# A change to a kernel

A Trainium2 kernel in raw Bass. Each change is traced through the code before it is run; then its result is given, and at the end why.

## The inputs

From the reference program:

~~~python
kernel_name = 'mk_dlrm_tower_d1_rec_r8_059f27'
~~~

The reference program's inputs, by name, type and shape:

~~~text
dense_ctx: float32 [2048, 16]
ids: int32 [2048, 26]
tbl_0: float32 [12500, 32]
tbl_1: float32 [1000, 32]
tbl_2: float32 [1250, 32]
tbl_3: float32 [1250, 32]
tbl_4: float32 [1250, 32]
tbl_5: float32 [1000, 32]
tbl_6: float32 [12500, 32]
tbl_7: float32 [1250, 32]
tbl_8: float32 [12500, 32]
tbl_9: float32 [1250, 32]
tbl_10: float32 [12500, 32]
tbl_11: float32 [12500, 32]
tbl_12: float32 [12500, 32]
tbl_13: float32 [125000, 32]
tbl_14: float32 [12500, 32]
tbl_15: float32 [125000, 32]
tbl_16: float32 [1000, 32]
tbl_17: float32 [12500, 32]
tbl_18: float32 [125000, 32]
tbl_19: float32 [12500, 32]
tbl_20: float32 [125000, 32]
tbl_21: float32 [1250, 32]
tbl_22: float32 [1250, 32]
tbl_23: float32 [125000, 32]
tbl_24: float32 [1250, 32]
tbl_25: float32 [1250, 32]
W_top1: float32 [272, 512]
b_top1: float32 [512]
W_top2: float32 [512, 256]
b_top2: float32 [256]
W_top3: float32 [256, 1]
L0_rec_W1: float32 [128, 26, 26]
L0_rec_b1: float32 [128]
L0_rec_W2: float32 [128, 128, 26]
L0_rec_b2: float32 [128]
~~~

## The kernel

This version passes the check below. Lines that stand in the diff are not repeated here, as marked.

~~~python
from contextlib import ExitStack
import concourse.bass as bass
from concourse import mybir
F32 = mybir.dt.float32
I32 = mybir.dt.int32
U32 = mybir.dt.uint32
ALU = mybir.AluOpType
ACT = mybir.ActivationFunctionType
P = 128
F = 26
K = 32
Q4 = P // K
NB = 2048
BLK = 2 * P
BLOCKS = NB // BLK
# ... lines 16 to 71 stand in the diff
        def sb(name, shape, dt=F32):
            return ctx.enter_context(nc.sbuf_tensor(name + "_sb", shape, dt))
# ... lines 74 to 89 stand in the diff
        GA = sb("gram_ab", [P, 2, BLK])
        w1_sb = sb("w1", [P, F, F])
        w1s = sb("w1_sym", [P, V1W])
        w2_sb = sb("w2", [P, F, H])
        scale_sb = sb("scale", [P, NS])
# ... lines 95 to 103 stand in the diff
        wt2_sb = sb("w_top2", [P, D1 // P, D2])
        bt2_sb = sb("b_top2", [P, D2 // P])
        wt3_sb = sb("w_top3", [P, D2 // P])
# ... lines 107 to 120 stand in the diff
        s_bk = sem("cin_bias_ready")
# ... lines 122 to 174 stand in the diff
            with pool.Fori(0, BLOCKS) as g:
                for u in range(2):
                    pool.wait_ge(s_et[u], g + FREE)
                    pool.tensor_copy(idx[u][:], idx_all[:, 2 * g + u, :]).then_inc(s_idx[u], 1)
                    pool.wait_ge(s_idx[u], g + 1)
                    pool.nop(nofuse=True)
                    for f in range(F):
                        pool.indirect_dma_start(
                            out=E[u][:, f * K:(f + 1) * K], out_offset=None, in_=tables[f],
                            in_offset=bass.IndirectOffsetOnAxis(ap=idx[u][:, f:f + 1].bitcast(U32), axis=0),
# ... lines 185 to 204 stand in the diff
                for s in range(4 * i, min(4 * i + 4, NS)):
# ... lines 206 to 370 stand in the diff
                dve.tensor_tensor(V[:, 4 * i:4 * i + n, :],
# ... lines 372 to 401 stand in the diff
    from concourse import mybir
    from concourse.bass_utils import run_bass_kernel_spmd as run
    nc = bacc.Bacc("TRN2", target_bir_lowering=False, num_devices=1)
    arrays = {}
    def given(name, a):
        arrays[name] = np.ascontiguousarray(a)
        return nc.dram_tensor(name, arrays[name].shape, mybir.dt.from_np(arrays[name].dtype),
                              kind="ExternalInput").ap()
    args = [
        given("ids", inputs["ids"]),
        [given(f"tbl_{f}", inputs[f"tbl_{f}"]) for f in range(F)],
        given("dense_t", np.asarray(inputs["dense_ctx"]).T),
        given("w1", inputs["L0_rec_W1"]),
        given("w2t", np.asarray(inputs["L0_rec_W2"]).transpose(1, 2, 0)),
        given("b1", np.asarray(inputs["L0_rec_b1"]).reshape(H, 1)),
        given("b2", np.asarray(inputs["L0_rec_b2"]).reshape(H, 1)),
        given("w_top1_in", inputs["W_top1"]),
        given("b_top1_in", np.asarray(inputs["b_top1"]).reshape(D1 // P, P).T),
        given("w_top2_in", inputs["W_top2"]),
        given("b_top2_in", np.asarray(inputs["b_top2"]).reshape(D2 // P, P).T),
        given("w_top3_in", np.asarray(inputs["W_top3"]).reshape(D2 // P, P).T),
        given("weight_scale", weight_scale(np)),
        given("identity", np.eye(P, dtype=np.float32)),
    ]
    out = nc.dram_tensor("y_out", (NB, 1), F32, kind="ExternalOutput").ap()
    dlrm_program(nc, *args, out)
    return run(nc, [arrays], core_ids=[0]).results[0]["y_out"]
~~~

## The check

Each version is built for the chip and then run in the instruction-level simulator with its race detector on. The run must end, and the outputs must be finite and agree with the reference within bounds. A version can fail by a data race, a semaphore race, a deadlock, NaN or inf, wrong values, a read of memory that it has not written, or a refusal by the build. The simulator fills memory that was never written with NaN and refuses most reads of bytes that still belong to an earlier tile.

## Change 1, to the kernel above

~~~diff
--- before.py
+++ after.py
@@ -16,56 +16,67 @@
 OCT = 4
 H = 128
 D1, D2, DC = 512, 256, 16
-NA, NX = 13, 5
-NY = NA - 2
-J0 = NY
+P1, P2, C2, C1, S1, S2 = 0, 4, 8, 13, 15, 20
+NA = C1
 def triangle(lo, hi):
     return [(l, l + 1, l, hi) for l in range(lo, hi)]
-SEG_A = [(0, NX, NX, NY), (NY, NA, 0, NY), (NY, NY + 1, NY, NA), (NY + 1, NA, NY + 1, NA)]
-SEG_XY = triangle(0, NX) + triangle(NX, NY)
-SEG_B = triangle(NA, F)
 def place(segs, c):
     out = []
     for s in segs:
         out.append((c,) + s)
         c += (s[1] - s[0]) * (s[3] - s[2])
     return out, c
-PA, C_XY = place(SEG_A, F)
-PXY, C_B = place(SEG_XY, C_XY)
-PB, NQ = place(SEG_B, C_B)
-R0 = C_B
-R1 = NQ - C_XY
-N0 = F - J0 + 1
-N1 = F + 1
+SEG_A, C_S = place(triangle(C1, S1) + [(C1, S1, S1, F), (S1, S2, S2, F)], F)
+SEG_S, C_ONE = place(triangle(S1, S2) + triangle(S2, F), C_S)
+SEG_P, C_B = place(triangle(P1, P2) + triangle(P2, C2), C_ONE + 1)
+SEG_B, NQ = place([(P1, P2, P2, C2), (P1, C2, C2, C1)] + triangle(C2, C1), C_B)
+LO0, HI0 = NA, C_B
+LO1, HI1 = C_S, NQ
+R0, R1 = HI0 - LO0, HI1 - LO1
+N0 = 1 + S1
+N1 = F - C2 + 1
+NC = F + 2
 GJ = 9
-S_J0, S_U, S_G0, S_J1 = 0, F - J0, F - J0 + 1, F - J0 + 2
-S_G1, S_AB = S_J1 + F, S_J1 + F + 1
+S_G0 = 0
+S_J0 = 1
+S_J1 = S_J0 + S1
+S_G1 = S_J1 + F - C2
+S_AB = S_G1 + 1
 NS = S_AB + 2
-V1W = F * F + 2
+V1W = NA * F + (F - NA) ** 2 + 1
+assert R0 <= P and R1 <= P and N0 * Q4 * 8 <= 512 and N1 * Q4 * 4 <= 512 and V1W <= 512
 def weight_scale(np):
     pair = {}
-    for c, l0, l1, m0, m1 in PA + PXY + PB:
+    for c, l0, l1, m0, m1 in SEG_A + SEG_S + SEG_P + SEG_B:
         for l in range(l0, l1):
             for m in range(m0, m1):
-                pair[c + (l - l0) * (m1 - m0) + m - m0] = (min(l, m), max(l, m))
+                pair[c + (l - l0) * (m1 - m0) + m - m0] = (l, m)
     w = np.zeros((P, NS), np.float32)
     times = {1: 6, 2: 2, 3: 1}
-    for r in range(F, R0):
-        l, m = pair[r]
-        w[r, S_G0] = 0.5 if l == m else 1.0
-        for j in range(max(J0, m), F):
-            w[r, S_J0 + j - J0] = 1.0 / times[len({l, m, j})]
-    w[:F, S_U] = 1.0
-    for r in range(R1):
-        l, m = pair[C_XY + r]
-        if l >= NA:
-            w[r, S_G1] = 0.5 if l == m else 1.0
-        for j in range(F):
-            own = (j < NA or j >= m) if l >= NA else (j < NY and (j >= m or j < NX <= l))
-            if own:
-                w[r, S_J1 + j] = 1.0 / times[len({l, m, j})]
+    for c, (l, m) in pair.items():
+        once = {j: 1.0 / times[len({l, m, j})] for j in range(F)}
+        if LO0 <= c < HI0:
+            r = c - LO0
+            if l >= NA:
+                w[r, S_G0] = 0.5 if l == m else 1.0
+                js = [j for j in range(S1) if j < NA or j <= l]
+            else:
+                js = [j for j in range(C2) if j >= m or (j < P2 <= l)]
+            for j in js:
+                w[r, S_J0 + j] = once[j]
+        if LO1 <= c < HI1:
+            r = c - LO1
+            if l < NA:
+                w[r, S_G1] = 0.5 if l == m else 1.0
+                js = [j for j in range(C2, F) if j >= m]
+            else:
+                js = [j for j in range(S1, F) if j >= m or (j < S2 <= l)]
+            for j in js:
+                w[r, S_J1 + j - C2] = once[j]
+    w[C_ONE - LO0, S_J0:S_J0 + S1] = 1.0
+    w[C_ONE - LO1, S_J1 + S1 - C2:S_J1 + F - C2] = 1.0
     w[:GJ * NA, S_AB] = 1.0
-    w[:(F - NA - GJ) * NA, S_AB + 1] = 1.0
+    w[:(NA - GJ) * NA, S_AB + 1] = 1.0
     return w
 def dlrm_program(nc, ids, tables, dense_t, w1, w2t, b1, b2, wt1, bt1, wt2, bt2, wt3, scale, ident, out):
     with ExitStack() as ctx:
@@ -74,16 +85,18 @@
         def sem(name):
             return ctx.enter_context(nc.semaphore(name))
         bank = ctx.enter_context(nc.psum_tensor("bank", [P, 8, 512], F32))
-        shared = sb("shared", [P, max(F * V1W, (N0 + N1) * BLK + NS * H)])
+        T_BANK = (0, 1)
+        HALF_BANK = (2, 3)
+        Z_BANK = (7, 6)
+        T_W, V_W = (N0 + N1) * BLK, NS * H
+        shared = sb("shared", [P, max(F * V1W, T_W + V_W)])
         V1 = shared[:, 0:F * V1W].rearrange("p (j x) -> p j x", x=V1W)
-        V1p = V1[:, :, 0:F * F].rearrange("p j (l m) -> p j l m", m=F)
         T0 = shared[:, 0:N0 * BLK].rearrange("p (j b) -> p j b", b=BLK)
-        T1 = shared[:, N0 * BLK:(N0 + N1) * BLK].rearrange("p (j b) -> p j b", b=BLK)
-        V = shared[:, (N0 + N1) * BLK:(N0 + N1) * BLK + NS * H].rearrange("p (s h) -> p s h", h=H)
-        Qb = [sb(f"products{u}", [P, max(NQ * K, NS * P)]) for u in range(2)]
-        Q = [q[:, 0:NQ * K].rearrange("p (c b) -> p c b", b=K) for q in Qb]
-        SP = Qb[1][:, 0:NS * P].rearrange("p (s r) -> p s r", r=P)
-        BD = [sb(f"blockdiag{u}", [P, K, Q4, N1]) for u in range(2)]
+        T1 = shared[:, N0 * BLK:T_W].rearrange("p (j b) -> p j b", b=BLK)
+        V = shared[:, T_W:T_W + V_W].rearrange("p (s h) -> p s h", h=H)
+        Q = [sb(f"products{u}", [P, NQ, K]) for u in range(2)]
+        SP = Q[1][:].rearrange("p c b -> p (c b)")[:, 0:NS * P].rearrange("p (s r) -> p s r", r=P)
+        BD = [sb(f"blockdiag{u}", [P, K, Q4, NC]) for u in range(2)]
         E = [sb(f"embedding{u}", [P, F * K]) for u in range(2)]
         idx_all = sb("idx_all", [P, NB // P, F], I32)
         idx = [sb(f"idx{u}", [P, F], I32) for u in range(2)]
@@ -95,9 +108,7 @@
         ident_sb = sb("ident", [P, P])
         b_sb = sb("cin_bias", [P, 2])
         bk_sb = sb("cin_bias_k", [P, 2])
-        dense_y = sb("dense_and_y", [K + 1, NB])
-        dense_sb = dense_y[0:DC, :]
-        y_sb = dense_y[K:K + 1, :]
+        dense_sb = sb("dense", [DC, NB])
         wt1_sb = sb("w_top1", [P, 2, D1])
         wt1d_sb = sb("w_top1_dense", [DC, D1])
         bt1_sb = sb("b_top1", [P, D1 // P])
@@ -107,14 +118,17 @@
         z_sb = sb("z", [P, 2, BLK])
         h1_sb = sb("h1", [P, D1 // P, BLK])
         h2_sb = sb("h2", [P, D2 // P, BLK])
+        y_sb = sb("y", [1, BLK])
         s_ids = sem("ids_loaded")
-        s_wload = sem("cin_weights_loaded")
+        s_w1load = sem("w1_loaded")
+        s_w2load = [sem(f"w2_loaded{n}") for n in range(2)]
+        s_cload = sem("constants_loaded")
         s_tload = sem("top_weights_loaded")
-        s_zero = sem("zeroed")
+        s_zero = sem("blockdiag_zeroed")
+        s_ones = sem("blockdiag_ones")
         s_w1s = sem("w1_sym_ready")
         s_v1 = sem("v1_products_ready")
-        s_v1a = sem("v1_copied_by_act")
-        s_v1d = sem("v1_copied_by_dve")
+        s_v1c = [sem("v1_copied_by_act"), sem("v1_copied_by_dve")]
         s_add = sem("weight_sums_step")
         s_vt = sem("weights_transposed")
         s_v = sem("weights_scaled")
@@ -122,53 +136,57 @@
         s_idx = [sem(f"tile_indices_copied{u}") for u in range(2)]
         s_emb = [sem(f"embeddings_gathered{u}") for u in range(2)]
         s_et = [sem(f"embeddings_transposed{u}") for u in range(2)]
-        s_q = [sem(f"products_ready{u}") for u in range(2)]
-        s_bd = [sem(f"blockdiag_ready{u}") for u in range(2)]
+        s_q = [sem(f"tile_operands_ready{u}") for u in range(2)]
         s_p0 = sem("octet_rows0_ready")
-        s_p1 = [sem(f"octet_rows1_ready{u}") for u in range(2)]
+        s_p1 = [sem(f"half_rows1_ready{u}") for u in range(2)]
         s_e0 = [sem(f"rows0_copied{r}") for r in range(2)]
-        s_e1 = [sem(f"rows1_copied{r}") for r in range(2)]
+        s_e1 = [sem(f"rows1_copied{k}") for k in range(2)]
         s_gab = sem("gram_ab_moved")
-        s_z = sem("z_ready")
-        s_za = sem("z1_copied_by_act")
-        s_zd = sem("z2_copied_by_dve")
+        s_z2 = sem("z2_ready")
+        s_z1 = sem("z1_ready")
+        s_zc = sem("z_copied")
         s_h1 = sem("h1_ready")
-        s_h1a = sem("h1_copied_by_act")
-        s_h1d = sem("h1_copied_by_dve")
+        s_h1c = sem("h1_copied")
         s_h2 = sem("h2_ready")
-        s_h2a = sem("h2_copied_by_act")
-        s_h2d = sem("h2_copied_by_dve")
+        s_h2c = sem("h2_copied")
         s_y = sem("y_ready")
-        s_yd = sem("y_copied_by_dve")
+        s_yc = sem("y_copied")
         s_out = sem("y_stored")
         FREE = 1
         GATHERED = 16 * F
-        W_LOADS = 16 * 7
-        T_LOADS = 16 * 7
+        HALVES = 2 * OCT
         QUADS = -(-NS // 4)
+        M1, M2 = D1 // P, D2 // P
         block = ctx.enter_context(nc.Block())
         @block.sync
         def _(sp):
-            sp.dma_start(idx_all[:], ids.rearrange("(t p) f -> p t f", p=P)).then_inc(s_ids, 16)
-            for dst, src in ((w1_sb[:], w1), (w2_sb[:], w2t), (scale_sb[:], scale), (ident_sb[:], ident),
-                             (w1s[:, F * F:F * F + 1], b1), (b_sb[:, 0:1], b1), (b_sb[:, 1:2], b2)):
-                sp.dma_start(dst, src).then_inc(s_wload, 16)
-            for dst, src in ((dense_sb, dense_t),
+            sp.dma_start(w1_sb[:], w1).then_inc(s_w1load, 16)
+            sp.dma_start(w1s[:, V1W - 1:V1W], b1).then_inc(s_w1load, 16)
+            sp.dma_start(w2_sb[:, 0:6, :], w2t[:, 0:6, :]).then_inc(s_w2load[0], 16)
+            sp.dma_start(w2_sb[:, 6:F, :], w2t[:, 6:F, :]).then_inc(s_w2load[1], 16)
+            for dst, src in ((scale_sb[:], scale), (ident_sb[:], ident), (b_sb[:, 0:1], b1), (b_sb[:, 1:2], b2)):
+                sp.dma_start(dst, src).then_inc(s_cload, 16)
+            for dst, src in ((dense_sb[:], dense_t),
                              (wt1_sb[:], wt1[0:2 * H].rearrange("(c p) n -> p c n", p=P)),
                              (wt1d_sb[:], wt1[2 * H:2 * H + DC]),
                              (wt2_sb[:], wt2.rearrange("(c p) n -> p c n", p=P)),
                              (bt1_sb[:], bt1), (bt2_sb[:], bt2), (wt3_sb[:], wt3)):
                 sp.dma_start(dst, src).then_inc(s_tload, 16)
-            with sp.Fori(0, BLOCKS) as g:
+            def spread_gram(g):
                 for r in range(2):
                     sp.wait_ge(s_e0[r], OCT * (g + 1) + FREE)
-                sp.wait_ge(s_z, g + FREE)
-                for n in range(F - NA):
-                    r = n % GJ * NA
-                    sp.dma_start(GA[r:r + NA, n // GJ, :], T0[0:NA, NA - J0 + n, :]).then_inc(s_gab, 16)
-            sp.wait_ge(s_yd, BLOCKS)
-            sp.dma_start(out.rearrange("b o -> o b"), y_sb).then_inc(s_out, 16)
-            sp.wait_ge(s_out, 16)
+                for j in range(NA):
+                    r = j % GJ * NA
+                    sp.dma_start(GA[r:r + NA, j // GJ, :], T0[0:NA, 1 + j, :]).then_inc(s_gab, 16)
+            def store(g):
+                sp.wait_ge(s_yc, g + 1)
+                sp.dma_start(out.rearrange("(g b) o -> g o b", b=BLK)[g], y_sb[:]).then_inc(s_out, 16)
+            spread_gram(0)
+            with sp.Fori(1, BLOCKS) as g:
+                spread_gram(g)
+                store(g - 1)
+            store(BLOCKS - 1)
+            sp.wait_ge(s_out, 16 * (BLOCKS + FREE))
         @block.gpsimd
         def _(pool):
             pool.wait_ge(s_ids, 16)
@@ -185,20 +203,18 @@
                         ).then_inc(s_emb[u], 16)
         @block.tensor
         def _(pe):
-            pe.wait_ge(s_wload, W_LOADS)
+            pe.wait_ge(s_w1load, 32)
             pe.wait_ge(s_w1s, 1)
-            half = V1W // 2
             for j in range(F):
-                if j >= 4:
-                    pe.wait_ge((s_v1a, s_v1d)[j % 2], (j - 4) // 2 + 1)
-                b = j % 4 * 2
-                for n in range(2):
-                    mm = pe.matmul(bank[:, b + n, 0:half], w2_sb[:, j, :], w1s[:, n * half:(n + 1) * half],
-                                   start=True, stop=True)
-                mm.then_inc(s_v1, 1)
-            pe.wait_ge(s_v1a, F // 2)
-            pe.wait_ge(s_v1d, F // 2)
+                if j in (0, 6):
+                    pe.wait_ge(s_w2load[j // 6], 16)
+                if j >= 8:
+                    pe.wait_ge(s_v1c[j % 2], (j - 8) // 2 + 1)
+                pe.matmul(bank[:, j % 8, 0:V1W], w2_sb[:, j, :], w1s[:], start=True, stop=True).then_inc(s_v1, 1)
+            for k in range(2):
+                pe.wait_ge(s_v1c[k], F // 2)
             pe.wait_ge(s_add, 4)
+            pe.wait_ge(s_cload, 16 * 4)
             for i in range(QUADS):
                 if i >= 8:
                     pe.wait_ge(s_v, i - 7)
@@ -206,165 +222,219 @@
                     mm = pe.transpose(bank[:, i % 8, s % 4 * H:(s % 4 + 1) * H], SP[:, s, :], ident_sb[:])
                 mm.then_inc(s_vt, 1)
             pe.wait_ge(s_v, QUADS)
-            pe.wait_ge(s_tload, T_LOADS)
-            pe.sem_inc(s_z, FREE)
+            pe.sem_inc(s_z1, FREE)
             for u in range(2):
                 pe.sem_inc(s_p1[u], FREE)
-            with pe.Fori(0, BLOCKS) as g:
-                for u in range(2):
-                    pe.wait_ge(s_q[u], g + 1)
-                    pe.wait_ge(s_bd[u], g + 1)
-                    for o in range(OCT):
-                        r = o % 2
-                        pe.wait_ge(s_e0[r], OCT * g + 2 * u + o // 2 + FREE)
-                        for b in range(8):
-                            mm = pe.matmul(bank[0:R0, r, b * Q4 * N0:(b + 1) * Q4 * N0],
-                                           Q[u][:, 0:R0, 8 * o + b], BD[u][:, 8 * o + b, :, J0:N1],
-                                           start=True, stop=True)
-                        mm.then_inc(s_p0, 1)
-                        pe.wait_ge(s_e1[r], OCT * g + 2 * u + o // 2 + FREE)
-                        for b in range(8):
-                            mm = pe.matmul(bank[0:R1, 2 + 2 * r + b // 4, b % 4 * Q4 * N1:(b % 4 + 1) * Q4 * N1],
-                                           Q[u][:, C_XY:NQ, 8 * o + b], BD[u][:, 8 * o + b, :, :],
-                                           start=True, stop=True)
+            def tile_sums(g, u):
+                pe.wait_ge(s_q[u], g + 1)
+                for o in range(OCT):
+                    r = o % 2
+                    pe.wait_ge(s_e0[r], OCT * g + 2 * u + o // 2 + FREE)
+                    for b in range(8):
+                        mm = pe.matmul(bank[0:R0, T_BANK[r], b * Q4 * N0:(b + 1) * Q4 * N0],
+                                       Q[u][:, LO0:HI0, 8 * o + b], BD[u][:, 8 * o + b, :, 0:N0],
+                                       start=True, stop=True)
+                    mm.then_inc(s_p0, 1)
+                    for k in range(2):
+                        pe.wait_ge(s_e1[k], HALVES * g + OCT * u + o + FREE)
+                        for b in range(4):
+                            mm = pe.matmul(bank[0:R1, HALF_BANK[k], b * Q4 * N1:(b + 1) * Q4 * N1],
+                                           Q[u][:, LO1:HI1, 8 * o + 4 * k + b],
+                                           BD[u][:, 8 * o + 4 * k + b, :, NC - N1:NC], start=True, stop=True)
                         mm.then_inc(s_p1[u], 1)
+            def z_rows0(g):
                 for r in range(2):
                     pe.wait_ge(s_e0[r], OCT * (g + 1) + FREE)
-                    pe.wait_ge(s_e1[r], OCT * (g + 1) + FREE)
-                for s in range(N0):
-                    pe.matmul(bank[:, 6, 0:BLK], V[0:R0, S_J0 + s, :], T0[0:R0, s, :], start=(s == 0), stop=False)
-                for s in range(F):
-                    pe.matmul(bank[:, 6, 0:BLK], V[0:R1, S_J1 + s, :], T1[0:R1, s, :], start=False, stop=(s == F - 1))
-                pe.matmul(bank[:, 7, 0:BLK], V[0:R0, S_G0, :], T0[0:R0, N0 - 1, :], start=True, stop=False)
-                pe.matmul(bank[:, 7, 0:BLK], V[0:R1, S_G1, :], T1[0:R1, N1 - 1, :], start=False, stop=False)
-                pe.wait_ge(s_gab, 16 * (F - NA) * (g + 1))
-                for c, rows in enumerate((GJ * NA, (F - NA - GJ) * NA)):
-                    mm = pe.matmul(bank[:, 7, 0:BLK], V[0:rows, S_AB + c, :], GA[0:rows, c, :],
+                for s in range(1, N0):
+                    pe.matmul(bank[:, Z_BANK[1], 0:BLK], V[0:R0, s, :], T0[0:R0, s, :], start=(s == 1), stop=False)
+            def z_rest(g):
+                for k in range(2):
+                    pe.wait_ge(s_e1[k], HALVES * (g + 1) + FREE)
+                for s in range(N1 - 1):
+                    mm = pe.matmul(bank[:, Z_BANK[1], 0:BLK], V[0:R1, S_J1 + s, :], T1[0:R1, s, :],
+                                   start=False, stop=(s == N1 - 2))
+                mm.then_inc(s_z2, 1)
+                pe.matmul(bank[:, Z_BANK[0], 0:BLK], V[0:R0, S_G0, :], T0[0:R0, 0, :], start=True, stop=False)
+                pe.matmul(bank[:, Z_BANK[0], 0:BLK], V[0:R1, S_G1, :], T1[0:R1, N1 - 1, :], start=False, stop=False)
+                pe.wait_ge(s_gab, 16 * NA * (g + 1))
+                for c, rows in enumerate((GJ * NA, (NA - GJ) * NA)):
+                    mm = pe.matmul(bank[:, Z_BANK[0], 0:BLK], V[0:rows, S_AB + c, :], GA[0:rows, c, :],
                                    start=False, stop=(c == 1))
-                mm.then_inc(s_z, 1)
-                pe.wait_ge(s_za, g + 1)
-                pe.wait_ge(s_zd, g + 1)
-                for c in range(D1 // P):
+                mm.then_inc(s_z1, 1)
+            def top1(g):
+                pe.wait_ge(s_zc, 2 * (g + 1))
+                for c in range(M1):
                     n = slice(c * P, (c + 1) * P)
-                    pe.matmul(bank[:, 2 + c, 0:BLK], wt1d_sb[:, n], dense_sb[:, bass.ds(g * BLK, BLK)],
-                              start=True, stop=False)
-                    pe.matmul(bank[:, 2 + c, 0:BLK], wt1_sb[:, 0, n], z_sb[:, 0, :], start=False, stop=False)
-                    pe.matmul(bank[:, 2 + c, 0:BLK], wt1_sb[:, 1, n], z_sb[:, 1, :],
+                    h = bank[:, Z_BANK[c % 2], 0:BLK]
+                    if c >= 2:
+                        pe.wait_ge(s_h1c, M1 * g + c - 1)
+                    pe.matmul(h, wt1_sb[:, 0, n], z_sb[:, 0, :], start=True, stop=False)
+                    pe.matmul(h, wt1_sb[:, 1, n], z_sb[:, 1, :], start=False, stop=False)
+                    pe.matmul(h, wt1d_sb[:, n], dense_sb[:, bass.ds(g * BLK, BLK)],
                               start=False, stop=True).then_inc(s_h1, 1)
-                pe.wait_ge(s_h1a, 2 * (g + 1))
-                pe.wait_ge(s_h1d, 2 * (g + 1))
-                for c in range(D2 // P):
-                    for k in range(D1 // P):
-                        mm = pe.matmul(bank[:, c, 0:BLK], wt2_sb[:, k, c * P:(c + 1) * P], h1_sb[:, k, :],
-                                       start=(k == 0), stop=(k == D1 // P - 1))
+            def top2(g):
+                pe.wait_ge(s_h1c, M1 * (g + 1))
+                for c in range(M2):
+                    for k in range(M1):
+                        mm = pe.matmul(bank[:, Z_BANK[1 - c], 0:BLK], wt2_sb[:, k, c * P:(c + 1) * P], h1_sb[:, k, :],
+                                       start=(k == 0), stop=(k == M1 - 1))
                     mm.then_inc(s_h2, 1)
-                pe.wait_ge(s_h2a, g + 1)
-                pe.wait_ge(s_h2d, g + 1)
-                for k in range(D2 // P):
-                    mm = pe.matmul(bank[0:1, 6, 0:BLK], wt3_sb[:, k:k + 1], h2_sb[:, k, :],
-                                   start=(k == 0), stop=(k == D2 // P - 1))
+            def top3(g):
+                pe.wait_ge(s_h2c, M2 * (g + 1))
+                for k in range(M2):
+                    mm = pe.matmul(bank[0:1, Z_BANK[0], 0:BLK], wt3_sb[:, k:k + 1], h2_sb[:, k, :],
+                                   start=(k == 0), stop=(k == M2 - 1))
                 mm.then_inc(s_y, 1)
+            tile_sums(0, 0)
+            tile_sums(0, 1)
+            z_rows0(0)
+            z_rest(0)
+            pe.wait_ge(s_tload, 16 * 7)
+            with pe.Fori(1, BLOCKS) as g:
+                tile_sums(g, 0)
+                top1(g - 1)
+                tile_sums(g, 1)
+                top2(g - 1)
+                z_rows0(g)
+                top3(g - 1)
+                pe.wait_ge(s_yc, g)
+                z_rest(g)
+            top1(BLOCKS - 1)
+            top2(BLOCKS - 1)
+            top3(BLOCKS - 1)
         @block.scalar
         def _(act):
+            act.dma_start(idx_all[:], ids.rearrange("(t p) f -> p t f", p=P)).then_inc(s_ids, 16)
+            for u in range(2):
+                ins = act.memzero(BD[u][:])
+            ins.then_inc(s_zero, 1)
             for j in range(0, F, 2):
                 act.wait_ge(s_v1, j + 1)
-                b = j % 4 * 2
-                act.activation(V1[:, j, :].rearrange("p (n x) -> p n x", n=2), bank[:, b:b + 2, 0:V1W // 2],
-                               ACT.Copy).then_inc(s_v1a, 1)
-            act.wait_ge(s_zero, 1)
+                act.activation(V1[:, j, :], bank[:, j % 8, 0:V1W], ACT.Copy).then_inc(s_v1c[0], 1)
             act.wait_ge(s_add, 4)
-            T0o = T0.rearrange("p j (u q o b) -> p u o j q b", u=2, q=Q4, o=OCT)
-            T1o = T1.rearrange("p j (u q o k b) -> p u o k j q b", u=2, q=Q4, o=OCT, k=2)
+            act.wait_ge(s_cload, 16 * 4)
+            act.wait_ge(s_tload, 16 * 7)
+            act.mul(bk_sb[:], b_sb[:], float(K)).then_inc(s_bk, 1)
+            act.wait_ge(s_bk, 1)
+            act.sem_inc(s_out, 16 * FREE)
             for r in range(2):
                 act.sem_inc(s_e0[r], FREE)
                 act.sem_inc(s_e1[r], FREE)
-            with act.Fori(0, BLOCKS) as g:
-                act.wait_ge(s_z, g + FREE)
-                for u in range(2):
-                    act.wait_ge(s_et[u], g + 1 + FREE)
-                    act.wait_ge(s_p1[u], OCT * g + FREE)
-                    for q in range(Q4):
-                        rows = slice(q * K, (q + 1) * K)
-                        ins = act.activation(BD[u][rows, :, q, 0:F],
-                                             Q[u][rows, 0:F, :].rearrange("p i b -> p b i"), ACT.Copy)
-                    ins.then_inc(s_bd[u], 1)
-                    for o in range(OCT):
-                        r = o % 2
-                        n = 2 * OCT * g + OCT * u + o
-                        act.wait_ge(s_p0, n + 1)
-                        act.activation(T0o[0:R0, u, o],
-                                       bank[0:R0, r, :].rearrange("p (b q j) -> p j q b", b=8, q=Q4),
-                                       ACT.Copy).then_inc(s_e0[r], 1)
-                        act.wait_ge(s_p1[u], OCT * g + o + 1 + FREE)
-                        for k in range(2):
-                            ins = act.activation(
-                                T1o[0:R1, u, o, k],
-                                bank[0:R1, 2 + 2 * r + k, 0:4 * Q4 * N1].rearrange("p (b q j) -> p j q b", b=4, q=Q4),
-                                ACT.Copy)
-                        ins.then_inc(s_e1[r], 1)
-                act.wait_ge(s_bk, 1)
-                act.wait_ge(s_z, g + 1 + FREE)
-                act.activation(z_sb[:, 0, :], bank[:, 7, 0:BLK], ACT.Identity, bias=bk_sb[:, 0:1]).then_inc(s_za, 1)
-                for c in (0, 2):
-                    act.wait_ge(s_h1, 4 * g + c + 1)
-                    act.activation(h1_sb[:, c, :], bank[:, 2 + c, 0:BLK], ACT.Relu,
-                                   bias=bt1_sb[:, c:c + 1]).then_inc(s_h1a, 1)
-                act.wait_ge(s_h2, 2 * g + 1)
-                act.activation(h2_sb[:, 0, :], bank[:, 0, 0:BLK], ACT.Relu,
-                               bias=bt2_sb[:, 0:1]).then_inc(s_h2a, 1)
+            T0o = T0.rearrange("p j (u q o b) -> p u o j q b", u=2, q=Q4, o=OCT)
+            T1o = T1.rearrange("p j (u q o k b) -> p u o k j q b", u=2, q=Q4, o=OCT, k=2)
+            def copy_sums(g, u):
+                if u == 0:
+                    act.wait_ge(s_z1, g + FREE)
+                for o in range(OCT):
+                    r = o % 2
+                    act.wait_ge(s_p0, HALVES * g + OCT * u + o + 1)
+                    act.activation(T0o[0:R0, u, o],
+                                   bank[0:R0, T_BANK[r], :].rearrange("p (b q j) -> p j q b", b=8, q=Q4),
+                                   ACT.Copy).then_inc(s_e0[r], 1)
+                    for k in range(2):
+                        act.wait_ge(s_p1[u], HALVES * g + 2 * o + k + 1 + FREE)
+                        act.activation(T1o[0:R1, u, o, k],
+                                       bank[0:R1, HALF_BANK[k], 0:4 * Q4 * N1].rearrange(
+                                           "p (b q j) -> p j q b", b=4, q=Q4),
+                                       ACT.Copy).then_inc(s_e1[k], 1)
+            def copy_z(g):
+                act.wait_ge(s_z2, g + 1)
+                act.activation(z_sb[:, 1, :], bank[:, Z_BANK[1], 0:BLK], ACT.Identity,
+                               bias=bk_sb[:, 1:2]).then_inc(s_zc, 1)
+                act.wait_ge(s_z1, g + 1 + FREE)
+                act.activation(z_sb[:, 0, :], bank[:, Z_BANK[0], 0:BLK], ACT.Identity,
+                               bias=bk_sb[:, 0:1]).then_inc(s_zc, 1)
+            def copy_h1(g):
+                for c in range(M1):
+                    act.wait_ge(s_h1, M1 * g + c + 1)
+                    act.activation(h1_sb[:, c, :], bank[:, Z_BANK[c % 2], 0:BLK], ACT.Relu,
+                                   bias=bt1_sb[:, c:c + 1]).then_inc(s_h1c, 1)
+            def copy_h2(g):
+                for c in range(M2):
+                    act.wait_ge(s_h2, M2 * g + c + 1)
+                    act.activation(h2_sb[:, c, :], bank[:, Z_BANK[1 - c], 0:BLK], ACT.Relu,
+                                   bias=bt2_sb[:, c:c + 1]).then_inc(s_h2c, 1)
+            def copy_y(g):
+                act.wait_ge(s_out, 16 * (g + FREE))
+                act.wait_ge(s_y, g + 1)
+                act.activation(y_sb[:], bank[0:1, Z_BANK[0], 0:BLK], ACT.Copy).then_inc(s_yc, 1)
+            copy_sums(0, 0)
+            copy_sums(0, 1)
+            copy_z(0)
+            with act.Fori(1, BLOCKS) as g:
+                copy_sums(g, 0)
+                copy_h1(g - 1)
+                copy_sums(g, 1)
+                copy_h2(g - 1)
+                copy_y(g - 1)
+                copy_z(g)
+            copy_h1(BLOCKS - 1)
+            copy_h2(BLOCKS - 1)
+            copy_y(BLOCKS - 1)
         @block.vector
         def _(dve):
             for u in range(2):
                 dve.sem_inc(s_et[u], FREE)
-            dve.memset(w1s[:, F * F + 1:V1W], 0.0)
-            dve.wait_ge(s_wload, W_LOADS)
-            dve.tensor_tensor(w1s[:, 0:F * F].rearrange("p (l m) -> p l m", m=F), w1_sb[:],
-                              w1_sb[:].rearrange("p l m -> p m l"), ALU.add).then_inc(s_w1s, 1)
-            dve.tensor_scalar(bk_sb[:], b_sb[:], float(K), None, ALU.mult).then_inc(s_bk, 1)
-            for u in range(2):
-                dve.memset(BD[u][:], 0.0)
+            def pairs(t, j0, j1, l0, l1, m0, m1):
+                low = t[:, :, 0:NA * F].rearrange("p j (l m) -> p j l m", m=F)
+                high = t[:, :, NA * F:V1W - 1].rearrange("p j (l m) -> p j l m", m=F - NA)
+                if l1 <= NA:
+                    return low[:, j0:j1, l0:l1, m0:m1]
+                if m1 <= NA:
+                    return low[:, j0:j1, m0:m1, l0:l1].rearrange("p j m l -> p j l m")
+                return high[:, j0:j1, l0 - NA:l1 - NA, m0 - NA:m1 - NA]
+            w1v = w1s[:].unsqueeze(1)
+            turned = w1_sb[:].rearrange("p m l -> p l m")
+            dve.wait_ge(s_w1load, 32)
+            dve.tensor_tensor(pairs(w1v, 0, 1, 0, NA, 0, F).squeeze(1), w1_sb[:, 0:NA, :], turned[:, 0:NA, :], ALU.add)
+            dve.tensor_tensor(pairs(w1v, 0, 1, NA, F, NA, F).squeeze(1), w1_sb[:, NA:F, NA:F],
+                              turned[:, NA:F, NA:F], ALU.add).then_inc(s_w1s, 1)
             dve.memset(SP, 0.0).then_inc(s_add, 1)
-            dve.wait_ge(s_add, 1)
+            dve.memset(Q[0][:, C_ONE, :], 1.0)
+            dve.wait_ge(s_zero, 1)
             for u in range(2):
                 for q in range(Q4):
-                    ins = dve.memset(BD[u][q * K:(q + 1) * K, :, q, F:N1], 1.0)
-            ins.then_inc(s_zero, 1)
+                    for c in (0, NC - 1):
+                        ins = dve.memset(BD[u][q * K:(q + 1) * K, :, q, c:c + 1], 1.0)
+            ins.then_inc(s_ones, 1)
             for j in range(1, F, 2):
                 dve.wait_ge(s_v1, j + 1)
-                b = j % 4 * 2
-                dve.tensor_copy(V1[:, j, :].rearrange("p (n x) -> p n x", n=2),
-                                bank[:, b:b + 2, 0:V1W // 2]).then_inc(s_v1d, 1)
-            dve.wait_ge(s_v1a, F // 2)
-            dve.wait_ge(s_v1d, F // 2)
-            sums = [(S_J0, J0, F, 0, PA + PXY), (S_J1, 0, NY, C_XY, PXY), (S_J1, 0, F, C_XY, PB)]
-            def target(s0, j0, j1, c0, seg):
+                dve.tensor_copy(V1[:, j, :], bank[:, j % 8, 0:V1W]).then_inc(s_v1c[1], 1)
+            for k in range(2):
+                dve.wait_ge(s_v1c[k], F // 2)
+            dve.wait_ge(s_add, 1)
+            dve.wait_ge(s_w1s, 1)
+            sums = [(S_J0, LO0, 0, NA, SEG_A + SEG_S), (S_J0, LO0, NA, S1, SEG_A + SEG_S), (S_J0, LO0, 0, C2, SEG_P),
+                    (S_J1 - C2, LO1, S1, F, SEG_S), (S_J1 - C2, LO1, C2, F, SEG_P + SEG_B)]
+            parts = [(s0, c0, j0, j1, seg) for s0, c0, j0, j1, segs in sums for seg in segs]
+            def target(s0, c0, j0, j1, seg):
                 c, l0, l1, m0, m1 = seg
                 n = (l1 - l0) * (m1 - m0)
-                return SP[:, s0:s0 + j1 - j0, c - c0:c - c0 + n].rearrange("p j (l m) -> p j l m", l=l1 - l0)
-            for s0, j0, j1, c0, segs in sums:
-                for seg in segs:
-                    c, l0, l1, m0, m1 = seg
-                    ins = dve.tensor_tensor(target(s0, j0, j1, c0, seg), V1p[:, j0:j1, l0:l1, m0:m1],
-                                            V1p[:, m0:m1, l0:l1, j0:j1].rearrange("p m l j -> p j l m"), ALU.add)
+                return SP[:, s0 + j0:s0 + j1, c - c0:c - c0 + n].rearrange("p j (l m) -> p j l m", l=l1 - l0)
+            for s0, c0, j0, j1, seg in parts:
+                _, l0, l1, m0, m1 = seg
+                ins = dve.tensor_tensor(target(s0, c0, j0, j1, seg), pairs(V1, j0, j1, l0, l1, m0, m1),
+                                        pairs(V1, m0, m1, l0, l1, j0, j1).rearrange("p m l j -> p j l m"), ALU.add)
             ins.then_inc(s_add, 1)
             dve.wait_ge(s_add, 2)
-            for s0, j0, j1, c0, segs in sums:
-                for seg in segs:
-                    c, l0, l1, m0, m1 = seg
-                    ins = dve.tensor_tensor(target(s0, j0, j1, c0, seg), target(s0, j0, j1, c0, seg),
-                                            V1p[:, l0:l1, m0:m1, j0:j1].rearrange("p l m j -> p j l m"), ALU.add)
+            for s0, c0, j0, j1, seg in parts:
+                _, l0, l1, m0, m1 = seg
+                ins = dve.tensor_tensor(target(s0, c0, j0, j1, seg), target(s0, c0, j0, j1, seg),
+                                        pairs(V1, l0, l1, m0, m1, j0, j1).rearrange("p l m j -> p j l m"), ALU.add)
             ins.then_inc(s_add, 1)
-            w1p = w1s[:, 0:F * F].rearrange("p (l m) -> p l m", m=F)
-            dve.tensor_copy(SP[:, S_U, 0:F], V1[:, :, F * F])
-            for s, c0, segs in ((S_G0, 0, PA + PXY), (S_G1, C_XY, PB)):
+            dve.tensor_copy(SP[:, S_J0:S_J0 + S1, C_ONE - LO0], V1[:, 0:S1, V1W - 1])
+            dve.tensor_copy(SP[:, S_J1 + S1 - C2:S_J1 + F - C2, C_ONE - LO1], V1[:, S1:F, V1W - 1])
+            for s, c0, segs in ((S_G0, LO0, SEG_A + SEG_S), (S_G1, LO1, SEG_P + SEG_B)):
                 for c, l0, l1, m0, m1 in segs:
                     n = (l1 - l0) * (m1 - m0)
-                    dve.tensor_copy(SP[:, s, c - c0:c - c0 + n].rearrange("p (l m) -> p l m", l=l1 - l0),
-                                    w1p[:, l0:l1, m0:m1])
-            for c, (ja, jb) in enumerate(((NA, NA + GJ), (NA + GJ, F))):
-                ins = dve.tensor_copy(SP[:, S_AB + c, 0:(jb - ja) * NA].rearrange("p (j i) -> p j i", i=NA),
-                                      w1p[:, ja:jb, 0:NA])
+                    dve.tensor_copy(SP[:, s:s + 1, c - c0:c - c0 + n].rearrange("p s (l m) -> p s l m", l=l1 - l0),
+                                    pairs(w1v, 0, 1, l0, l1, m0, m1))
+            for c, (ja, jb) in enumerate(((0, GJ), (GJ, NA))):
+                ins = dve.tensor_copy(
+                    SP[:, S_AB + c:S_AB + c + 1, 0:(jb - ja) * (F - NA)].rearrange("p s (j i) -> p s j i", i=F - NA),
+                    pairs(w1v, 0, 1, ja, jb, NA, F))
             ins.then_inc(s_add, 1)
+            dve.wait_ge(s_cload, 16 * 4)
             for i in range(QUADS):
                 n = min(4, NS - 4 * i)
                 dve.wait_ge(s_vt, i + 1)
@@ -372,30 +442,23 @@
                                   bank[:, i % 8, 0:n * H].rearrange("p (s h) -> p s h", h=H),
                                   scale_sb[:, 4 * i:4 * i + n].unsqueeze(2).broadcast_to([P, n, H]),
                                   ALU.mult).then_inc(s_v, 1)
+            dve.memset(Q[1][:, C_ONE, :], 1.0)
             with dve.Fori(0, BLOCKS) as g:
                 for u in range(2):
                     dve.wait_ge(s_emb[u], GATHERED * (g + 1))
-                    dve.wait_ge(s_p1[u], OCT * g + FREE)
+                    dve.wait_ge(s_p1[u], HALVES * g + FREE)
                     dve.transpose(Q[u][:, 0:F, :].rearrange("p i b -> p (i b)"), E[u][:]).then_inc(s_et[u], 1)
                     dve.wait_ge(s_et[u], g + 1 + FREE)
-                    for c, l0, l1, m0, m1 in PA + PXY + PB:
+                    for q in range(Q4):
+                        rows = slice(q * K, (q + 1) * K)
+                        dve.tensor_copy(BD[u][rows, :, q, 1:1 + F], Q[u][rows, 0:F, :].rearrange("p i b -> p b i"))
+                    for c, l0, l1, m0, m1 in SEG_A + SEG_S + SEG_P + SEG_B:
                         L, M = l1 - l0, m1 - m0
                         ins = dve.tensor_tensor(
                             Q[u][:, c:c + L * M, :].rearrange("p (l m) b -> p l m b", l=L),
                             Q[u][:, l0:l1, :].unsqueeze(2).broadcast_to([P, L, M, K]),
                             Q[u][:, m0:m1, :].unsqueeze(1).broadcast_to([P, L, M, K]), ALU.mult)
                     ins.then_inc(s_q[u], 1)
-                dve.wait_ge(s_z, g + 1 + FREE)
-                dve.tensor_scalar(z_sb[:, 1, :], bank[:, 6, 0:BLK], bk_sb[:, 1:2], None, ALU.add).then_inc(s_zd, 1)
-                for c in (1, 3):
-                    dve.wait_ge(s_h1, 4 * g + c + 1)
-                    dve.tensor_scalar(h1_sb[:, c, :], bank[:, 2 + c, 0:BLK], bt1_sb[:, c:c + 1], 0.0,
-                                      ALU.add, ALU.max).then_inc(s_h1d, 1)
-                dve.wait_ge(s_h2, 2 * g + 2)
-                dve.tensor_scalar(h2_sb[:, 1, :], bank[:, 1, 0:BLK], bt2_sb[:, 1:2], 0.0,
-                                  ALU.add, ALU.max).then_inc(s_h2d, 1)
-                dve.wait_ge(s_y, g + 1)
-                dve.tensor_copy(y_sb[:, bass.ds(g * BLK, BLK)], bank[0:1, 6, 0:BLK]).then_inc(s_yd, 1)
 def kernel(**inputs):
     import numpy as np
     import concourse.bacc as bacc
~~~

### Trace

1. Hunks in order.
 - Constants: new groups 0/4/8/13/15/20, new `SEG_*`, `LO/HI`, `N0`, `N1`, `NC`, `NS`, `V1W`, and `weight_scale`.
 - Allocation: `shared`, `Q`, `SP`, `BD` are re-sized; bank names `T_BANK=(0,1)`, `HALF_BANK=(2,3)`, `Z_BANK=(7,6)` are new; `dense_sb` and `y_sb` are split.
 - Semaphores: split loads, `s_v1c`, `s_ones`, `s_z1`, `s_z2`, `s_zc`, `s_h1c`, `s_h2c`, `s_yc`.
 - SP: load order, `spread_gram`, a store per block on `s_out`.
 - PE: one matmul per `j` for V1; `tile_sums`, `z_rows0`, `z_rest`, `top1`, `top2`, `top3` pipelined one block behind.
 - ACT: `idx_all` load, BD zeroing, all PSUM evacuation in the loop.
 - DVE: `pairs`, the sums, ones columns, BD copies; its z/h1/h2/y work is gone.

2. Shapes. SEG_A holds 3+22+30 = 55 pairs, so `C_S` = 81. SEG_S holds 36, `C_ONE` = 117. SEG_P runs 118..137, `C_B` = 138. SEG_B holds 16+40+15 = 71, `NQ` = 209. `R0` = 125, `R1` = 128, `N0` = 16, `N1` = 19, `NC` = 28, `NS` = 37, `V1W` = 338+169+1 = 508. Outputs take 16·4·8 = 512 and 19·4·4 = 304 floats, inside one bank each. The asserts hold. `shared` shrinks from 17628 to 13696 floats, while Q, BD and y grow by about 2.3 KB together; space is no concern.

3. Does the weighting cover every triple once? High pairs with `j < 13` give low-high-high; `j` in 13,14 with `j <= l` gives all-high with that minimum. SEG_P in T0 gives all triples inside 0..7. In T1, every low pair with `j >= m`, `j >= 8` gives the rest of low-low-any. SEG_S gives all triples inside 15..25. Coverage is exact. Each `sums` part writes SP where its scale is non-zero, and the parts are disjoint. The ones row is 104 in T0 and 36 in T1, carrying `j` 0..14 and 15..25. The values agree.

4. Are all bytes of `w1s` written? Columns 0..337 and 338..506 come from two adds, 507 from the `b1` load; PE waits `s_w1load` 32 and `s_w1s` 1. The V1 bank reuse wait at `j` = 8 is `s_v1c[0] >= 1`, ACT's copy of `j` = 0; at `j` = 9 it is DVE's copy of 1. Closed.

5. BD. ACT zeroes, DVE waits `s_zero`, writes columns 0 and 27, and later columns 1..26. PE reads after `s_q[u]`, raised by a later DVE instruction, and the ScalarE/VectorE queues are strict FIFO as "PSUM — Partial Sum Buffer" in the Trainium skill says. Nobody waits on `s_ones`, and nobody needs to. Reuse of BD and Q waits `s_p1[u] >= 8g+1`; PE adds 8 per block per tile. Is `Q[1]`'s ones row written over a live SP? It follows the last `s_vt` wait, so all transposes have read SP.

6. V overlaps V1 from float 8960. V is first written after `s_vt`, which follows PE's `s_add >= 4`, hence all V1 reads. T0/T1 writes by ACT also wait `s_add >= 4`. Ordered.

7. Tile sums. `s_e0[r]` gains 4 per block; PE waits 4g+2u+o//2+1. `s_e1[k]` gains 8 per block; PE waits 8g+4u+o+1. ACT waits 8g+4u+o+1 on `s_p0` and 8g+2o+k+2 on `s_p1[u]`. First trip and g=7 both match the production. T0/T1 of block g are rewritten after `s_z1 >= g+1`, which follows both z groups and `s_gab`. `s_gab` rises by 16·13 per block, waited in full. No gap.

8. `s_out` receives 16 from `act.sem_inc` and 16 per store. The first store needs `s_yc >= 1`, which follows the ACT increment, and each `copy_y` waits for all prior stores, so at most one store is in flight. "DMA: Bandwidth & Descriptors" in the Trainium skill asks for a dedicated semaphore that is 0 at its first DMA use; this one stands at 16. Nothing printed turns that into a failure in the simulator, so it stays a small risk.

9. The Z banks in `top1(0)`. PE waits `s_zc >= 2`, so both z copies are done. c=0 goes to bank 7, c=1 to bank 6, c=2 waits `s_h1c >= 1`, c=3 waits `s_h1c >= 2`. Closed.

10. `top2(0)`, run at g=1, waits `s_h1c >= 4`. Its c=0 writes `Z_BANK[1 - c]` = `Z_BANK[1]` = bank 6, c=1 writes bank 7. ACT reads them in `copy_h2(0)` and raises `s_h2c`. What does PE issue next?

11. The PE order at g=1 is `top2(0)`, `z_rows0(1)`, `top3(0)`. `z_rows0(1)` waits only `pe.wait_ge(s_e0[r], OCT * (g + 1) + FREE)`, value 9 for each r, then issues `pe.matmul(bank[:, Z_BANK[1], 0:BLK], ..., start=(s == 1)`, a write to bank 6, columns 0..255. Does `s_e0` = 9 imply that bank 6 has been read? ACT's order is `copy_sums(1, 1)`, then `copy_h2(0)`. The last `s_e0` increment lies inside `copy_sums(1, 1)` at o=3, ahead of `copy_h2(0)` in ACT's stream, and even ahead of two T1 copies. It therefore implies nothing about the bank 6 read.

12. Could another wait close it? `s_h2c` is waited only in `top3`, after `z_rows0`. `s_h1c >= 4` precedes the h2 matmuls. `s_yc` comes later still. ACT's own wait, `s_h2 >= 1`, orders its read after the h2 write but does not hold off PE. So ACT's read of bank 6 and PE's z write to the same bytes are unordered at g=1, g=4 and g=7 alike. "PSUM — Partial Sum Buffer" in the Trainium skill names simultaneous TensorE-write and ScalarE-read on one bank × quadrant as a collision.

13. Is there a deadlock before that? Block 0 needs only its sums, z and `s_tload`; at g=1 `copy_h1(0)` needs `top1(0)`, issued before `tile_sums(1, 1)`. Both streams run in matching order, so execution reaches the fault.

14. Weighing: the missing `s_h2c` wait before `z_rows0` holds in every schedule from g=1 and is met before any output comparison; overwritten h2 values would be a later symptom. The `s_out` preload and the builder's acceptance of `act.memzero` or `squeeze` are only possibilities. The forecast is a data race on PSUM bank 6 between PE and ACT.

Verdict before the run: it fails with a data race (chance of passing: 4 in 100).

### Result

The version failed with a data race.

~~~text
PsumBankConflict: PSUM bank conflict (core 0): Activation READ(bank) and the earlier PE WRITE(bank) both use PSUM bank 6, partitions 0-31, and nothing orders them: the earlier instruction is PE instruction #382 and engine Activation is only synchronized with PE instructions through #372.
Prior Instruction I-847 :  PE Matmult out=[dt.float32@bank_set+3072:[[4096, 128], [1, 256]]] in=[dt.float32@shared_sb_set+1536:[[13696, 125], [1, 256]], dt.float32@shared_sb_set+9728:[[13696, 125], [1, 128]]] start_tensor_calc=False stop_tensor_calc=False tile_size=(128, 128) tile_position=(0, 0) 
Current Instruction I-1116 : ACT Activation wait:S[h2_ready]>=R[Activation_tmp_1113] out=[dt.float32@h2_sb_set:[[512, 128], [1, 256]]] in=[dt.float32@bank_set+3072:[[4096, 128], [1, 256]], dt.float32@b_top2_sb_set:[[2, 128], [1, 1]], 1, 0] func=ActivationFunctionType.Relu  update:S[h2_copied]++1
~~~

## Trying a fix

Steps 11 and 12 found it: PE #382 is the s=6 matmul of `z_rows0`; the ACT read is `copy_h2`, c=0, bank 6, synchronized only through #372, the last h2 matmul of c=0. PE needs `s_h2c` at 2g-1 before `z_rows0(g)`.

~~~diff
--- before.py
+++ after.py
@@ -296,4 +296,5 @@
                 tile_sums(g, 1)
                 top2(g - 1)
+                pe.wait_ge(s_h2c, M2 * (g - 1) + 1)
                 z_rows0(g)
                 top3(g - 1)
~~~

The count 2g-1 is reached when ACT has copied bank 6 for block g-1, so no z matmul of block g can meet that read. `copy_h2(g - 1)` needs only `tile_sums(g, 1)` and `top2(g - 1)`, both issued earlier, so no deadlock arises. Bank 7 stays guarded by the full `s_h2c` wait in `top3` and by `s_yc`. What remains is a fault hidden so far: the preloaded `s_out`, or a wrong value. Passing is likely. Chance of passing: 88 in 100.

The patched version passed the check.

The run confirms that the wait for 2g-1 closes the reported race and that nothing it hid fails the check; the patched version was not run on a chip. It cures the fault. It gives up the overlap of z's first matmuls with ACT's last two T1 copies and with its copy of bank 6; the h2 copy out of bank 7 may still overlap them.

## Why change 1 failed

A matmul that rewrites data in a PSUM bank must be ordered after the completion of every read of the data that it replaces. Here the rule applies because `Z_BANK[1 - c]` puts h2 where the next block's z accumulates.

The old kernel kept h2 in banks 0 and 1, and PE waited on `s_h2a` and `s_h2d` right after those matmuls.

A chip run (not run) could be harmed: z can overwrite unread h2, and the collision named in step 12 would be `PSUM_COLLISION`.

The trace in hindsight. Steps 10 to 12 decided it: they traced bank 6, the `s_e0` target of 9 and ACT's order to the pair reported.

Step 7 is loose in "T0/T1 of block g are rewritten after `s_z1 >= g+1`": that value gates the writes for block g; block g's data is overwritten by block g+1, which waits for g+2. Its conclusion stands.

The patched version, different only by the added wait, settles step 8's preloaded `s_out` for this check and step 14's doubts on `act.memzero` and `squeeze`. The chip side of the `s_out` preload stays not run.

To carry over. When a software-pipelined stage moves its output to a PSUM bank that the next block's accumulation also uses, check that the accumulation's first matmul is ordered after the copy out of that bank. A semaphore raised by an earlier instruction in the reader's stream does not prove that copy.
